# A change to a kernel

A Trainium2 kernel in raw Bass. Each change is traced through the code before it is run; then its result is given, and at the end why.

## The inputs

From the reference program:

~~~python
kernel_name = 'mk_conv_seq_d1_conv_nchw256_r4_f70084'
_drawn_inputs = setup_inputs
def setup_inputs(seed: int=0):
    np.random.seed(seed)
    _w = jnp.asarray
    def _rec_inputs():
        import jax
        import jax.numpy as jnp
        _gk = jax.random.key(seed)
        x = -0.0002091 + 1 * jax.random.normal(jax.random.fold_in(_gk, 1), (32, 64, 56, 56), jnp.float32)
        return x
    x = _rec_inputs()
    def _L0_conv_setup():
        import jax, jax.numpy as jnp
        import numpy as np
        EPS = 1e-05
        def _conv3x3(x, w, stride=1):
            return jax.lax.conv_general_dilated(x, w, window_strides=(stride, stride), padding=((1, 1), (1, 1)), dimension_numbers=('NCHW', 'OIHW', 'NCHW'))
        def _bn(x, gamma, beta, mean, var):
            inv = gamma * jax.lax.rsqrt(var + EPS)
            return x * inv[None, :, None, None] + (beta - mean * inv)[None, :, None, None]
        key = jax.random.key(seed)
        ks = jax.random.split(key, 11)
        N, C, H, W = (32, 64, 56, 56)
        x = jax.random.normal(ks[0], (N, C, H, W), dtype=jnp.float32)
        fan = C * 9
        w1 = jax.random.normal(ks[1], (C, C, 3, 3), dtype=jnp.float32) / np.sqrt(fan)
        w2 = jax.random.normal(ks[2], (C, C, 3, 3), dtype=jnp.float32) / np.sqrt(fan)
        g1 = jax.random.uniform(ks[3], (C,), dtype=jnp.float32, minval=0.5, maxval=1.5)
        b1 = jax.random.normal(ks[4], (C,), dtype=jnp.float32) * 0.1
        m1 = jax.random.normal(ks[5], (C,), dtype=jnp.float32) * 0.1
        v1 = jax.random.uniform(ks[6], (C,), dtype=jnp.float32, minval=0.5, maxval=1.5)
        g2 = jax.random.uniform(ks[7], (C,), dtype=jnp.float32, minval=0.5, maxval=1.5)
        b2 = jax.random.normal(ks[8], (C,), dtype=jnp.float32) * 0.1
        m2 = jax.random.normal(ks[9], (C,), dtype=jnp.float32) * 0.1
        v2 = jax.random.uniform(ks[10], (C,), dtype=jnp.float32, minval=0.5, maxval=1.5)
        return {'x': x, 'w1': w1, 'g1': g1, 'b1': b1, 'm1': m1, 'v1': v1, 'w2': w2, 'g2': g2, 'b2': b2, 'm2': m2, 'v2': v2}
    _L0_conv_all = _L0_conv_setup()
    _L0_conv_in = {k: v for k, v in _L0_conv_all.items() if k in ('w1', 'g1', 'b1', 'm1', 'v1', 'w2', 'g2', 'b2', 'm2', 'v2')}
    del _L0_conv_all
    return {'x': x, 'L0_conv_w1': _L0_conv_in['w1'], 'L0_conv_g1': _L0_conv_in['g1'], 'L0_conv_b1': _L0_conv_in['b1'], 'L0_conv_m1': _L0_conv_in['m1'], 'L0_conv_v1': _L0_conv_in['v1'], 'L0_conv_w2': _L0_conv_in['w2'], 'L0_conv_g2': _L0_conv_in['g2'], 'L0_conv_b2': _L0_conv_in['b2'], 'L0_conv_m2': _L0_conv_in['m2'], 'L0_conv_v2': _L0_conv_in['v2']}
def setup_inputs(seed=0):
    import zlib
    import numpy as np
    out = dict(_drawn_inputs(seed))
    spreads = {}
    factors = {}
    for name, (base, spread) in spreads.items():
        noise = np.random.default_rng([zlib.crc32(name.encode()), seed]).standard_normal(out[name].shape)
        drawn = base * np.exp(spread * noise) if base else spread * noise
        out[name] = jnp.asarray(drawn.astype(out[name].dtype))
    for name, factor in factors.items():
        out[name] = (out[name] * factor).astype(out[name].dtype)
    return out
~~~

## The kernel

This version passes the check below. Lines that stand in the diff are not repeated here, as marked.

~~~python
from contextlib import ExitStack
import concourse.bass as bass
from concourse import mybir
F32 = mybir.dt.float32
F32R = mybir.dt.float32r
ALU = mybir.AluOpType
ACT = mybir.ActivationFunctionType
EPS = 1e-5
XBUFS = 2
ROWS, COLUMNS = 56, 56
TBUFS = 4
OUTER = {1: {3: 0, 0: 1}, 2: {3: 0, 0: 1}}
WARM_UP = 5
EVEN, ODD, SUM_T1, SUM_T2 = range(4)
def residual_block(nc, x, w1, w2, params, out):
    N, _, C, _ = x.shape
    H, W = ROWS, COLUMNS
    P = 2 * C
# ... lines 19 to 57 stand in the diff
        psum = ctx.enter_context(nc.psum_tensor("psum", [P, 2, 4, 512], F32))
        x_in = [sem(f"x_in{i}") for i in range(XBUFS)]
        w_in = {1: sem("w1_in"), 2: sem("w2_in")}
        bn_in = sem("bn_in")
        mat_zeroed = sem("mat_zeroed")
        zeroed = sem("zeroed")
        bits_set = sem("bits_set")
        var_ready = sem("var_ready")
        std_ready = sem("std_ready")
        inv_ready = sem("inv_ready")
        bn_step = {1: sem("bn_step1"), 2: sem("bn_step2")}
        scale_ready = {1: sem("scale1_ready"), 2: sem("scale2_ready")}
        bias_ready = sem("bias_ready")
        prep = {1: sem("prep1"), 2: sem("prep2")}
        outer_taps = {1: sem("outer_taps1"), 2: sem("outer_taps2")}
# ... lines 73 to 84 stand in the diff
        joined = {1: sem("joined1"), 2: sem("joined2")}
        outer = {1: sem("outer1"), 2: sem("outer2")}
        hidden_ready = sem("hidden_ready")
        out_ready = sem("out_ready")
        stored = [sem("stored_a"), sem("stored_b")]
        x_rows = x.rearrange("n p c r -> n (p c) r")
        out_rows = out.rearrange("n p c s (h r) -> n (p c) h s r", h=2)
        hid_data = hidden[:, 0:2 * (HPLANE + 1)].rearrange("p (s r) -> p s r", s=2)[:, :, 0:NP * (WQ + 1)] \
            .rearrange("p s (r c) -> p s r c", c=WQ + 1)
        hid_cols = hidden[:, 0:2 * HPLANE].rearrange("p (s r) -> p s r", s=2)[:, :, 0:NP * (WQ + 1)] \
            .rearrange("p s (r c) -> p s r c", c=WQ + 1)
        def wait(eng, semaphore, value):
            if isinstance(value, int) and value <= 0:
                return
            eng.wait_ge(semaphore, value)
# ... lines 100 to 109 stand in the diff
        def there_is(s, image):
            return not isinstance(s, int) or 0 <= image < N
        X_BLOCKS = ((0, 0, 1, 0), (0, 1, 0, 0), (0, 1, 1, 1), (1, 0, 0, 1), (1, 0, 1, 2), (1, 1, 0, 2))
        HID_BLOCKS = ((0, 0, 0, 1), (0, 0, 1, 0), (0, 1, 0, 0), (1, 0, 1, 2), (1, 1, 0, 2), (1, 1, 1, 1))
        FILTERS = {"inner1": (1, slice(1, 3)), "outer1": (1, slice(0, 4, 3)), "all2": (2, slice(0, 4))}
        def chain(eng, semaphore):
            done = [0]
            def after(ins):
                done[0] += 1
                ins.then_inc(semaphore, 1)
                eng.wait_ge(semaphore, done[0])
            return after
        def double_inner_filters(eng, conv, after):
            w, g, total = w_raw[conv], g_t[conv], g_sum[conv]
            after(eng.tensor_tensor(total[:], w[:, :, 0, :], w[:, :, 2, :], ALU.add))
            eng.tensor_tensor(g[:, 1], total[:], w[:, :, 1, :], ALU.add)
            after(eng.tensor_tensor(g[:, 2], total[:], w[:, :, 1, :], ALU.subtract))
        def double_outer_filters(conv):
            nc.scalar.wait_ge(w_in[conv], 16)
            nc.scalar.activation(g_t[conv][:, 0], w_raw[conv][:, :, 0, :], ACT.Copy, scale=2.0)
            nc.scalar.activation(g_t[conv][:, 3], w_raw[conv][:, :, 2, :], ACT.Copy,
                                 scale=-2.0).then_inc(outer_taps[conv], 1)
        def fill_matrix(copy, which, blocks):
            conv, filters = FILTERS[which]
            for far, ki, mo, kh in blocks:
                half = slice(ki * C, ki * C + C)
                ins = copy(wmat[conv][half, filters, far, mo * C:mo * C + C], g_t[conv][half, filters, kh, :])
            ins.then_inc(mat_filled[which], 1)
        def scale_matrix(eng, which):
            conv, filters = FILTERS[which]
            eng.wait_ge(mat_filled[which], 1)
            eng.wait_ge(scale_ready[conv], 1)
            part = wmat[conv][:, filters].rearrange("p i f (s c) -> p i (f s) c", c=C)
            row = inv[:, 2 + (conv - 1) * C:2 + conv * C]
            scale = row.unsqueeze(1).unsqueeze(1).broadcast_to((P, part.shape[1], 4, C))
            eng.tensor_tensor(part, part, scale, ALU.mult).then_inc(mat_ready[which], 1)
        def high_weights(which):
            conv, part = FILTERS[which]
            nc.scalar.wait_ge(mat_ready[which], 1)
            nc.scalar.activation(w_hi[conv][:, part], wmat[conv][:, part], ACT.Copy).then_inc(whi_ready[which], 1)
        def low_weights(eng, which):
            conv, part = FILTERS[which]
            eng.wait_ge(whi_ready[which], 1)
            eng.tensor_tensor(w_lo[conv][:, part], wmat[conv][:, part], w_hi[conv][:, part].bitcast(F32),
                              ALU.subtract).then_inc(wlo_ready[which], 1)
        def newton_step(eng, after, part):
            after(eng.tensor_tensor(tmp[:, part], inv[:, part], inv[:, part], ALU.mult))
# ... lines 157 to 178 stand in the diff
        def load(eng, n, k):
            eng.dma_start(x_sb[:, k % XBUFS, :], x_rows[n]).then_inc(x_in[k % XBUFS], 16)
        block = ctx.enter_context(nc.Block())
        @block.sync
        def _(sp):
# ... lines 184 to 211 stand in the diff
            after(pool.tensor_tensor(inv[:, row], inv[:, row], bn[:, 8 + C:8 + 2 * C], ALU.mult))
            pool.tensor_scalar(inv[:, row], inv[:, row], 0.5, None, ALU.mult).then_inc(scale_ready[2], 1)
            scale_matrix(pool, "inner1")
            scale_matrix(pool, "outer1")
            after = chain(pool, prep[2])
# ... lines 217 to 229 stand in the diff
            nc.vector.reciprocal(inv[:, 2 + C:], inv[:, 2 + C:]).then_inc(inv_ready, 1)
            dve.wait_ge(inv_ready, 1)
            newton_step(dve, after, part)
            nc.vector.tensor_tensor(inv[:, 0:2], inv[:, 0:2], bn[:, 0:2], ALU.mult)
            after(nc.vector.tensor_tensor(inv[:, row], inv[:, row], bn[:, 8:8 + C], ALU.mult))
# ... lines 235 to 252 stand in the diff
                nc.vector.tensor_tensor(x_part(x_lo, k, places), full,
                                        x_part(x_hi, k, places).bitcast(F32),
                                        ALU.subtract).then_inc(xlo_ready[which], 1)
            def join(conv, n, half, before):
                r0, r1 = (HALF1, HALF2)[conv - 1][half]
                width = (r1 - r0) * WQ
                dve.wait_ge(z_ready[conv], 2 * n + half + 1)
                dve.wait_ge(inner[conv], 2 * (2 * n + half) + 2)
                wait(dve, *((hidden_ready if before[0] == 1 else out_ready), 2 * before[1] + half + 1))
                t1 = psum[:, half, SUM_T1, 0:width].unsqueeze(1).broadcast_to((P, 2, width))
                nc.vector.tensor_tensor(psum[:, half, EVEN:ODD + 1, 0:width], t1, z[:, half, :, 0:width],
                                        ALU.add).then_inc(joined[conv], 1)
# ... lines 265 to 277 stand in the diff
                nc.vector.tensor_tensor(t_outer[:, :, rows], hid_cols[:, :, rows, 0:WQ],
                                        hid_cols[:, :, rows, 1:WQ + 1], ALU.subtract).then_inc(th_ready["outer"], 1)
            def split_hidden(which, n, b, half=None):
                full, hi, lo = hidden_parts(which, b, half)
                dve.wait_ge(hhi_ready[which], n + 1 + (half or 0))
                nc.vector.tensor_tensor(lo, full, hi.bitcast(F32), ALU.subtract).then_inc(hlo_ready[which], 1)
            def step(s, k):
                ahead, now, last = there_is(s, s + 1), there_is(s, s), there_is(s, s - 1)
                ka, kl = (k + 1) % 4, (k + 3) % 4
                if is_step(s, N):
# ... lines 288 to 300 stand in the diff
                if there_is(s, s - 2):
                    join(2, s - 2, 1, before_conv2(s - 2))
                if last:
                    sum_hidden(s - 1)
                    difference_hidden(s - 1)
# ... lines 306 to 321 stand in the diff
                    low_weights(dve, "inner1")
                if ahead:
                    split_x("inner", s + 1, ka)
                if last:
                    join(2, s - 1, 0, before_conv2(s - 1))
                if is_step(s, -1):
                    low_weights(dve, "outer1")
                if ahead:
                    split_x("outer", s + 1, ka)
# ... lines 331 to 337 stand in the diff
            act.wait_ge(var_ready, 1)
            nc.scalar.activation(inv[:], var[:], ACT.Sqrt).then_inc(std_ready, 1)
            def copy(to, taps):
                return nc.scalar.activation(to, taps, ACT.Copy)
            double_outer_filters(1)
            act.wait_ge(outer_taps[1], 1)
            act.wait_ge(mat_zeroed, 1)
            fill_matrix(copy, "outer1", X_BLOCKS)
            double_outer_filters(2)
# ... lines 347 to 353 stand in the diff
                j0, j1 = HALF2[half]
                width = (j1 - j0) * WQ
# ... lines 356 to 369 stand in the diff
                width = (r1 - r0) * WQ
                act.wait_ge(inner[conv], 2 * (2 * n + half) + 1)
                t2 = psum[:, half, SUM_T2, 0:width]
                nc.scalar.activation(z[:, half, 0, 0:width], t2, ACT.Identity, bias=bias[:, conv - 1:conv])
                nc.scalar.activation(z[:, half, 1, 0:width], t2, ACT.Identity, bias=bias[:, conv - 1:conv],
                                     scale=-1.0).then_inc(z_ready[conv], 1)
            def relu(rows, pairs, sums):
                return nc.scalar.activation(hid_data[rows, :, pairs, 0:WQ], sums[rows], ACT.Relu)
            def relu_hidden(n, half):
                k0, k1 = HALF1[half]
                act.wait_ge(outer[1], 2 * n + half + 1)
                wait(act, th_ready["outer"], n)
                src = psum[:, half, EVEN:ODD + 1, 0:(k1 - k0) * WQ].rearrange("p s (r q) -> p s r q", q=WQ)
                if half == 0:
                    relu(slice(0, C), 0, src[:, :, 0, :])
                    relu(slice(0, P), slice(1, k1), src[:, :, 1:, :]).then_inc(hidden_ready, 1)
                else:
                    end = k1 - k0 - 1
                    relu(slice(C, P), NP - 1, src[:, :, end, :])
                    relu(slice(0, P), slice(k0, NP - 1), src[:, :, 0:end, :]).then_inc(hidden_ready, 1)
            def relu_out(n, half):
                j0, j1 = HALF2[half]
                act.wait_ge(outer[2], 2 * n + half + 1)
                wait(act, stored[half], 16 * n)
                nc.scalar.activation(out_sb[:, half], psum[:, half, EVEN:ODD + 1, 0:(j1 - j0) * WQ],
                                     ACT.Relu).then_inc(out_ready, 1)
            def step(s, k):
                ahead, now, last = there_is(s, s + 1), there_is(s, s), there_is(s, s - 1)
# ... lines 398 to 409 stand in the diff
                    copy_sum(2, N - 1, 1)
                    return
                if is_step(s, 0):
                    act.wait_ge(prep[2], 2)
                    act.wait_ge(outer_taps[2], 1)
# ... lines 415 to 427 stand in the diff
                    copy_sum(1, s, 1)
                if last:
                    residual(s - 1, kl, 0)
                if there_is(s, s - 2):
                    relu_out(s - 2, 1)
                if last:
                    high_hidden("outer", s - 1, kl % 2)
                    copy_sum(2, s - 1, 0)
                    residual(s - 1, kl, 1)
                if is_step(s, 0):
                    high_weights("all2")
                if ahead:
                    high_x("inner", s + 1, ka)
                if is_step(s, -1):
                    high_weights("outer1")
                if now:
                    relu_hidden(s, 0)
                if ahead:
                    high_x("outer", s + 1, ka)
                if last:
                    copy_sum(2, s - 1, 1)
            run(act, step)
        @block.tensor
        def _(pe):
            def sum_products(conv, half, i, bank, passes, onto):
                r0, r1 = (HALF1, HALF2)[conv - 1][half]
                width = (r1 - r0) * WQ
                whole = 1 - half if conv == 1 else 0
# ... lines 456 to 493 stand in the diff
                                     start=True, stop=True).then_inc(bits_set, 1)
            for _ in range(WARM_UP):
                nc.tensor.matmul(psum[:, 1, ODD, 0:MAXN], hidden[:, 0:P], hidden[:, 0:MAXN],
                                 start=True, stop=True).then_inc(bits_set, 1)
            pe.wait_ge(wlo_ready["inner1"], 1)
            def step(s, k):
                now, last, store = there_is(s, s), there_is(s, s - 1), there_is(s, s - 2)
                if is_step(s, N):
                    for half in range(2):
                        outer_products(2, N - 2, k % 2, half)
                        inner_products_2(N - 1, half, half)
                    return
                for half in range(2):
                    if now:
                        pe.wait_ge(xlo_ready["inner"], s + 1)
                        wait(pe, joined[2], 2 * (s - 2) + half + 1)
                        for i, bank in ((2, SUM_T2), (1, SUM_T1)):
                            sum_products(1, half, i, bank, passes_of(1, i, k % 2), False).then_inc(inner[1], 1)
                    if store:
                        pe.wait_ge(hlo_ready["outer"], s if is_step(s, N + 1) else s - 1)
                        outer_products(2, s - 2, k % 2, half)
                if is_step(s, 1):
                    pe.wait_ge(wlo_ready["all2"], 1)
                for half in range(2):
                    if last:
                        inner_products_2(s - 1, half)
                    if is_step(s, 0):
                        pe.wait_ge(wlo_ready["outer1"], 1)
                    if now:
                        pe.wait_ge(xlo_ready["outer"], s + 1)
                        outer_products(1, s, k % 2, half)
            run(pe, step)
def kernel(**inputs):
    import numpy as np
    import concourse.bacc as bacc
    from concourse.bass_utils import run_bass_kernel_spmd
    given = {name: np.asarray(a) for name, a in inputs.items()}
    batch, channels, height, width = given["x"].shape
    planes = np.transpose(given["x"].reshape(batch, channels, height // 2, 2, width // 2, 2), (0, 3, 1, 5, 2, 4))
    even = np.pad(planes[:, :, :, 0], ((0, 0),) * 4 + ((0, 1),)).reshape(batch, 2, channels, -1)
    odd = np.pad(planes[:, :, :, 1], ((0, 0),) * 4 + ((1, 0),)).reshape(batch, 2, channels, -1)
    between = ((0, 0),) * 3
    arrays = {"x": np.concatenate([np.pad(even, between + ((0, 1),)), np.pad(odd, between + ((0, 3),))], axis=3)}
    for layer in (1, 2):
        w = np.transpose(given[f"L0_conv_w{layer}"], (1, 2, 3, 0))
        arrays[f"w{layer}"] = np.ascontiguousarray(np.concatenate([w, w]))
    columns = np.stack([given[f"L0_conv_{name}{layer}"] for name in "gvbm" for layer in (1, 2)], axis=1)
    columns = np.concatenate([columns, columns])
    row = np.concatenate([given[f"L0_conv_{name}{layer}"] for name in "gv" for layer in (1, 2)])
    arrays["params"] = np.concatenate([columns, np.broadcast_to(row, (len(columns), len(row)))], axis=1)
    nc = bacc.Bacc("TRN2", target_bir_lowering=False, num_devices=1)
    dram = {name: nc.dram_tensor(f"{name}_dram", a.shape, mybir.dt.from_np(a.dtype), kind="ExternalInput").ap()
             for name, a in arrays.items()}
    out = nc.dram_tensor("out_dram", (batch, 2, channels, 2, height * width // 4), F32, kind="ExternalOutput").ap()
    residual_block(nc, dram["x"], dram["w1"], dram["w2"], dram["params"], out)
    result = run_bass_kernel_spmd(nc, [{f"{name}_dram": a for name, a in arrays.items()}], core_ids=[0])
    found = result.results[0]["out_dram"].reshape(batch, 2, channels, 2, height // 2, width // 2)
    return np.ascontiguousarray(np.transpose(found, (0, 2, 4, 1, 5, 3))).reshape(batch, channels, height, width)
~~~

## The check

Each version is built for the chip and then run in the instruction-level simulator with its race detector on. The run must end, and the outputs must be finite and agree with the reference within bounds. A version can fail by a data race, a semaphore race, a deadlock, NaN or inf, wrong values, a read of memory that it has not written, or a refusal by the build. The simulator fills memory that was never written with NaN and refuses most reads of bytes that still belong to an earlier tile. The race detector takes semaphore waits and drains, with what follows from them, as order. Queue order serves between TensorE's matmuls and transposes, except in the row-tile case below; on another engine it does not order a compute instruction's write after an earlier compute instruction's read, whatever the distance. It also counts as data races, when nothing orders them, two engines on one PSUM bank and 32-partition quadrant, reads included; two matmuls from different row tiles of one tiling mode into one bank and quadrant; and two Pool instructions in which different Q7 cores both read or both write the same 16 partitions, the cores being counted from each operand's start partition. A wait on an engine's compute instruction covers its earlier compute instructions. Most reads of SBUF or PSUM bytes last written under another tensor's name are refused, padding included.

## Change 1, to the kernel above

~~~diff
--- before.py
+++ after.py
@@ -19,39 +19,44 @@
     NQ = H // 2
     NP = NQ + 1
     WQ = W // 2
-    assert P == 128 and N % 4 == 0
+    assert P == 128 and N % 4 == 0 and N > 8
     HALF1 = ((0, (NP + 1) // 2), ((NP + 1) // 2, NP))
     HALF2 = ((0, NQ // 2), (NQ // 2, NQ))
     MAXN = HALF1[0][1] * WQ
     HPLANE = NP * (WQ + 1) + 1
     XPLANE = NQ * (WQ + 1) + 1
+    RUN = NQ * (WQ + 1)
     with ExitStack() as ctx:
         def sb(name, shape, dt=F32):
             return ctx.enter_context(nc.sbuf_tensor(name, shape, dt))
         def sem(name):
             return ctx.enter_context(nc.semaphore(name))
         x_sb = sb("x_sb", [P, XBUFS, 2 * (XPLANE + 1)])
-        x_outer = sb("x_outer", [P, 2, NQ, WQ])
-        x_inner = sb("x_inner", [P, TBUFS, 2, NQ, WQ])
-        x_hi = sb("x_hi", [P, 2, 4, NQ + 2, WQ], F32R)
-        x_lo = sb("x_lo", [P, 2, 4, NQ + 2, WQ], F32R)
+        x_outer = sb("x_outer", [P, 2, 2, RUN])
+        x_inner = sb("x_inner", [P, TBUFS, 2, RUN])
+        x_hi = sb("x_hi", [P, 2, 4, NQ, WQ], F32R)
+        x_lo = sb("x_lo", [P, 2, 4, NQ, WQ], F32R)
         hidden = sb("hidden", [P, 2 * (HPLANE + 1)])
         t_inner = sb("t_inner", [P, 2, NP, WQ])
         t_outer = sb("t_outer", [P, 2, NP, WQ])
-        t1_hi = sb("t1_hi", [P, NP, WQ], F32R)
-        t1_lo = sb("t1_lo", [P, NP, WQ], F32R)
+        ti_hi = sb("ti_hi", [P, 2, NP, WQ], F32R)
+        ti_lo = sb("ti_lo", [P, 2, NP, WQ], F32R)
         h_hi = sb("h_hi", [P, 2, 2, NP, WQ], F32R)
         h_lo = sb("h_lo", [P, 2, 2, NP, WQ], F32R)
         z = sb("z", [P, 2, 2, MAXN])
         out_sb = sb("out_sb", [P, 2, 2, (NQ // 2) * WQ])
-        w_raw = {1: sb("w1_raw", [P, 3, 3, C]), 2: sb("w2_raw", [P, 3, 3, C])}
+        spare = {1: z[:].rearrange("p h s r -> p (h s r)"), 2: out_sb[:].rearrange("p h s r -> p (h s r)")}
+        def scratch(conv, at, kinds):
+            size = kinds * 3 * C
+            return spare[conv][:, at:at + size].rearrange("p (k h c) -> p k h c", k=kinds, h=3)
+        w_raw = {conv: scratch(conv, 0, 3) for conv in (1, 2)}
         bn = sb("bn", [P, 8 + 4 * C])
         var = sb("var", [P, 2 + 2 * C])
         inv = sb("inv", [P, 2 + 2 * C])
         tmp = sb("tmp", [P, 2 + 2 * C])
         bias = sb("bias", [P, 2])
-        g_t = {1: sb("g1_t", [P, 4, 3, C]), 2: sb("g2_t", [P, 4, 3, C])}
-        g_sum = {1: sb("g1_sum", [P, 3, C]), 2: sb("g2_sum", [P, 3, C])}
+        g_t = {conv: scratch(conv, 9 * C, 4) for conv in (1, 2)}
+        g_sum = {conv: scratch(conv, 21 * C, 1)[:, 0] for conv in (1, 2)}
         wmat = {1: sb("w1_mat", [P, 4, 2, P]), 2: sb("w2_mat", [P, 4, 2, P])}
         w_hi = {1: sb("w1_hi", [P, 4, 2, P], F32R), 2: sb("w2_hi", [P, 4, 2, P], F32R)}
         w_lo = {1: sb("w1_lo", [P, 4, 2, P], F32R), 2: sb("w2_lo", [P, 4, 2, P], F32R)}
@@ -73,12 +78,14 @@
         sets = ("inner1", "outer1", "all2")
         mat_filled, mat_ready, whi_ready, wlo_ready = (
             {which: sem(f"{what}_{which}") for which in sets} for what in ("filled", "mat", "whi", "wlo"))
-        tx_ready = {"inner": sem("tx_inner"), "outer": sem("tx_outer")}
+        negated = {"inner": sem("negated_inner"), "outer": sem("negated_outer")}
+        even_in = [sem(f"even_in{i}") for i in range(2)]
+        tx_ready = {which: [sem(f"tx_{which}{i}") for i in range(2)] for which in ("inner", "outer")}
         xhi_ready = {"inner": sem("xhi_inner"), "outer": sem("xhi_outer")}
         xlo_ready = {"inner": sem("xlo_inner"), "outer": sem("xlo_outer")}
-        th_ready = {"t1": sem("th_t1"), "t2": sem("th_t2"), "outer": sem("th_outer")}
-        hhi_ready = {"t1": sem("hhi_t1"), "outer": sem("hhi_outer")}
-        hlo_ready = {"t1": sem("hlo_t1"), "outer": sem("hlo_outer")}
+        th_ready = {"inner": sem("th_inner"), "outer": sem("th_outer")}
+        hhi_ready = {"inner": sem("hhi_inner"), "outer": sem("hhi_outer")}
+        hlo_ready = {"inner": sem("hlo_inner"), "outer": sem("hlo_outer")}
         inner = {1: sem("inner1"), 2: sem("inner2")}
         z_ready = {1: sem("z1_ready"), 2: sem("z2_ready")}
         res_ready = sem("res_ready")
@@ -100,10 +107,10 @@
         def run(eng, step):
             for s in (-1, 0, 1):
                 step(s, s % 4)
-            with eng.Fori(0, (N - 4) // 4) as turn:
+            with eng.Fori(0, (N - 8) // 4) as turn:
                 for k in range(4):
                     step(turn * 4 + (2 + k), (2 + k) % 4)
-            for s in range(N - 2, N + 2):
+            for s in range(N - 6, N + 2):
                 step(s, s % 4)
         def is_step(s, number):
             return isinstance(s, int) and s == number
@@ -157,22 +164,21 @@
             after(eng.tensor_tensor(tmp[:, part], tmp[:, part], var[:, part], ALU.mult))
             after(eng.tensor_scalar(tmp[:, part], tmp[:, part], -0.5, 1.5, ALU.mult, ALU.add))
             after(eng.tensor_tensor(inv[:, part], inv[:, part], tmp[:, part], ALU.mult))
-        def x_planes(k, step):
-            cells = x_sb[:, k % XBUFS, 0:2 * step].rearrange("p (s r) -> p s r", s=2)
-            return cells[:, :, 0:NQ * (WQ + 1)].rearrange("p s (j c) -> p s j c", c=WQ + 1)
-        def x_columns(k, parity):
-            return x_planes(k, XPLANE + 1)[:, parity, :, 0:WQ]
+        def runs(cells, first, step):
+            return cells[:, first:first + 2 * step].rearrange("p (s r) -> p s r", s=2)[:, :, 0:RUN]
         def x_full(which, k):
-            full, places = (x_outer[:], slice(0, 2)) if which == "outer" else (x_inner[:, k], slice(2, 4))
-            return full.rearrange("p s j q -> p s (j q)"), places
+            full, places = (x_outer[:, k % 2], slice(0, 2)) if which == "outer" else (x_inner[:, k], slice(2, 4))
+            return full.rearrange("p s (j c) -> p s j c", c=WQ + 1)[:, :, :, 0:WQ], places
         def x_part(t, k, places):
-            return t[:, k % 2, places, 1:NQ + 1, :].rearrange("p s j q -> p s (j q)")
+            return t[:, k % 2, places]
+        def until(n, k):
+            return (n - k % 2) * 8 + 16
         def hidden_rows(half):
             return slice(0, NP) if half is None else slice(*HALF1[half])
         def hidden_parts(which, b, half=None):
             rows = hidden_rows(half)
-            if which == "t1":
-                return t_inner[:, 0, rows], t1_hi[:, rows], t1_lo[:, rows]
+            if which == "inner":
+                return t_inner[:, :, rows], ti_hi[:, :, rows], ti_lo[:, :, rows]
             return t_outer[:, :, rows], h_hi[:, b, :, rows], h_lo[:, b, :, rows]
         def before_conv2(n):
             return (2, n - 1) if isinstance(n, int) and n == N - 1 else (1, n + 1)
@@ -184,28 +190,46 @@
             def store(n, half):
                 wait(sp, out_ready, 2 * n + half + 1)
                 sp.dma_start(out_rows[n][:, half], out_sb[:, half]).then_inc(stored[half], 16)
+            def load_even(n, k):
+                sp.dma_start(x_inner[:, k, 0], x_rows[n][:, 0:RUN]).then_inc(even_in[k % 2], 16)
             sp.dma_start(bn[:], params).then_inc(bn_in, 16)
             load(sp, 0, 0)
-            sp.dma_start(w_raw[2][:], w2).then_inc(w_in[2], 16)
+            load_even(0, 0)
+            sp.dma_start(w_raw[2], w2).then_inc(w_in[2], 16)
+            load(sp, 1, 1)
+            load_even(1, 1)
+            sp.wait_ge(negated["outer"], 1)
+            load(sp, 2, 2)
+            load_even(2, 2)
             def step(s, k):
-                if not isinstance(s, int) or s + 2 < N:
-                    wait(sp, tx_ready["outer"], s + 3 - XBUFS)
-                    load(sp, s + 2, k + 2)
+                if not isinstance(s, int) or s + 4 < N:
+                    wait(sp, negated["outer"], s + 3)
+                    load(sp, s + 4, k + 4)
                 if there_is(s, s - 2):
                     store(s - 2, 0)
                     store(s - 2, 1)
+                if not isinstance(s, int) or 0 <= s < N - 3:
+                    wait(sp, res_ready, 2 * s)
+                    load_even(s + 3, (k + 3) % 4)
             run(sp, step)
             for half in range(2):
                 sp.wait_ge(stored[half], 16 * N)
         @block.gpsimd
         def _(pool):
             nc.gpsimd.memset(wmat[1][:], 0.0).then_inc(mat_zeroed, 1)
-            for t in (x_hi, x_lo):
-                for b in range(2):
-                    for row in (0, NQ + 1):
-                        nc.gpsimd.memset(t[:, b, :, row, :].bitcast(F32), 0.0).then_inc(zeroed, 1)
             nc.gpsimd.memset(hidden[:], 0.0).then_inc(zeroed, 1)
             nc.gpsimd.memset(wmat[2][:], 0.0).then_inc(mat_zeroed, 1)
+            def add_inner(n, k):
+                pool.wait_ge(even_in[k % 2], until(n, k))
+                pool.wait_ge(negated["inner"], n + 1)
+                odd = x_rows[n][:, XPLANE + 1:XPLANE + 1 + RUN].unsqueeze(1).broadcast_to((P, 2, RUN))
+                pool.dma_start(x_inner[:, k], odd, accum_op=ALU.add).then_inc(tx_ready["inner"][k % 2], 16)
+            def add_outer(n, k):
+                pool.wait_ge(negated["outer"], n + 1)
+                pool.dma_start(x_outer[:, k % 2], runs(x_rows[n], 0, XPLANE),
+                               accum_op=ALU.add).then_inc(tx_ready["outer"][k % 2], 16)
+            add_inner(0, 0)
+            add_outer(0, 0)
             after, row = chain(pool, bn_step[2]), slice(2 + C, 2 + 2 * C)
             pool.wait_ge(inv_ready, 2)
             newton_step(pool, after, row)
@@ -217,13 +241,29 @@
             pool.wait_ge(w_in[2], 16)
             double_inner_filters(pool, 2, after)
             scale_matrix(pool, "all2")
-            low_weights(pool, "all2")
+            def step(s, k):
+                if is_step(s, 0):
+                    low_weights(pool, "all2")
+                if there_is(s, s + 2):
+                    add_inner(s + 2, (k + 2) % 4)
+                    add_outer(s + 2, (k + 2) % 4)
+            run(pool, step)
         @block.vector
         def _(dve):
             dve.wait_ge(w_in[1], 16)
             double_inner_filters(dve, 1, chain(dve, prep[1]))
             dve.wait_ge(mat_zeroed, 1)
             fill_matrix(nc.vector.tensor_copy, "inner1", X_BLOCKS)
+            def negate_x(n, k):
+                dve.wait_ge(x_in[k % XBUFS], until(n, k))
+                wait(dve, res_ready, 2 * (n - TBUFS) + 2)
+                cells = x_sb[:, k % XBUFS]
+                nc.vector.tensor_scalar(x_inner[:, k, 1], cells[:, 0:RUN], -1.0, None,
+                                        ALU.mult).then_inc(negated["inner"], 1)
+                wait(dve, xlo_ready["outer"], n - 1)
+                nc.vector.tensor_scalar(x_outer[:, k % 2], runs(cells, 1, XPLANE), -1.0, None,
+                                        ALU.mult).then_inc(negated["outer"], 1)
+            negate_x(0, 0)
             after, part, row = chain(dve, bn_step[1]), slice(0, 2 + C), slice(2, 2 + C)
             dve.wait_ge(std_ready, 1)
             nc.vector.reciprocal(inv[:, part], inv[:, part]).then_inc(inv_ready, 1)
@@ -235,18 +275,6 @@
             nc.vector.tensor_scalar(inv[:, row], inv[:, row], 0.5, None, ALU.mult).then_inc(scale_ready[1], 1)
             after(nc.vector.tensor_tensor(bias[:], bn[:, 6:8], inv[:, 0:2], ALU.mult))
             nc.vector.tensor_tensor(bias[:], bn[:, 4:6], bias[:], ALU.subtract).then_inc(bias_ready, 1)
-            def sum_x(n, k):
-                dve.wait_ge(x_in[k % XBUFS], (n - k % XBUFS) * (16 // XBUFS) + 16)
-                wait(dve, res_ready, 2 * (n - TBUFS) + 2)
-                nc.vector.tensor_tensor(x_inner[:, k, 0], x_columns(k, 0), x_columns(k, 1), ALU.add)
-            def difference_x(n, k):
-                nc.vector.tensor_tensor(x_inner[:, k, 1], x_columns(k, 1), x_columns(k, 0),
-                                        ALU.subtract).then_inc(tx_ready["inner"], 1)
-            def outer_x(n, k):
-                wait(dve, xlo_ready["outer"], n)
-                cells = x_planes(k, XPLANE)
-                nc.vector.tensor_tensor(x_outer[:], cells[:, :, :, 0:WQ], cells[:, :, :, 1:WQ + 1],
-                                        ALU.subtract).then_inc(tx_ready["outer"], 1)
             def split_x(which, n, k):
                 full, places = x_full(which, k)
                 dve.wait_ge(xhi_ready[which], n + 1)
@@ -265,13 +293,13 @@
             def sum_hidden(n, half=None):
                 rows = hidden_rows(half)
                 dve.wait_ge(hidden_ready, 2 * n + (2 if half is None else half + 1))
-                wait(dve, inner[2], 4 * n)
+                wait(dve, hlo_ready["inner"], n)
                 nc.vector.tensor_tensor(t_inner[:, 0, rows], hid_data[:, 0, rows, 0:WQ], hid_data[:, 1, rows, 0:WQ],
-                                        ALU.add).then_inc(th_ready["t1"], 1)
+                                        ALU.add)
             def difference_hidden(n, half=None):
                 rows = hidden_rows(half)
                 nc.vector.tensor_tensor(t_inner[:, 1, rows], hid_data[:, 1, rows, 0:WQ], hid_data[:, 0, rows, 0:WQ],
-                                        ALU.subtract).then_inc(th_ready["t2"], 1)
+                                        ALU.subtract).then_inc(th_ready["inner"], 1)
             def outer_hidden(n, half=None):
                 rows = hidden_rows(half)
                 wait(dve, hlo_ready["outer"], n)
@@ -288,13 +316,13 @@
                     sum_hidden(N - 1, 0)
                     difference_hidden(N - 1, 0)
                     outer_hidden(N - 1, 0)
+                    split_hidden("inner", N - 1, kl % 2, 0)
                     sum_hidden(N - 1, 1)
+                    difference_hidden(N - 1, 1)
                     join(2, N - 2, 1, before_conv2(N - 2))
-                    split_hidden("t1", N - 1, kl % 2, 0)
                     split_hidden("outer", N - 1, kl % 2, 0)
                     outer_hidden(N - 1, 1)
-                    difference_hidden(N - 1, 1)
-                    split_hidden("t1", N - 1, kl % 2, 1)
+                    split_hidden("inner", N - 1, kl % 2, 1)
                     join(2, N - 1, 0, before_conv2(N - 1))
                     split_hidden("outer", N - 1, kl % 2, 1)
                     return
@@ -306,16 +334,12 @@
                     outer_hidden(s - 1)
                 if now:
                     join(1, s, 0, (2, s - 2))
-                if ahead:
-                    sum_x(s + 1, ka)
-                if last:
-                    split_hidden("t1", s - 1, kl % 2)
-                if ahead:
-                    difference_x(s + 1, ka)
+                if there_is(s, s + 2):
+                    negate_x(s + 2, (k + 2) % 4)
+                if last:
+                    split_hidden("inner", s - 1, kl % 2)
                 if now:
                     join(1, s, 1, (2, s - 2))
-                if ahead:
-                    outer_x(s + 1, ka)
                 if last:
                     split_hidden("outer", s - 1, kl % 2)
                 if is_step(s, -1):
@@ -331,7 +355,7 @@
             run(dve, step)
         @block.scalar
         def _(act):
-            act.dma_start(w_raw[1][:], w1).then_inc(w_in[1], 16)
+            act.dma_start(w_raw[1], w1).then_inc(w_in[1], 16)
             act.wait_ge(bn_in, 16)
             nc.scalar.activation(var[:, 0:2], bn[:, 2:4], ACT.Copy, bias=EPS)
             nc.scalar.activation(var[:, 2:], bn[:, 8 + 2 * C:], ACT.Copy, bias=EPS).then_inc(var_ready, 1)
@@ -347,7 +371,7 @@
             high_weights("inner1")
             def high_x(which, n, k):
                 full, places = x_full(which, k)
-                act.wait_ge(tx_ready[which], n + 1)
+                act.wait_ge(tx_ready[which][k % 2], until(n, k))
                 wait(act, outer[1], 2 * (n - 1))
                 nc.scalar.activation(x_part(x_hi, k, places), full, ACT.Copy).then_inc(xhi_ready[which], 1)
             def residual(n, k, half):
@@ -356,14 +380,13 @@
                 before = before_conv2(n)
                 act.wait_ge(joined[before[0]], 2 * before[1] + half + 1)
                 for i, bank, share in ((0, SUM_T1, 0.5), (1, SUM_T2, -0.5)):
-                    ins = nc.scalar.activation(psum[:, half, bank, 0:width],
-                                               x_inner[:, k, i, j0:j1, :].rearrange("p j q -> p (j q)"),
-                                               ACT.Copy, scale=share)
+                    ins = nc.scalar.activation(psum[:, half, bank, 0:width].rearrange("p (j q) -> p j q", q=WQ),
+                                               x_full("inner", k)[0][:, i, j0:j1], ACT.Copy, scale=share)
                 ins.then_inc(res_ready, 1)
             def high_hidden(which, n, b, half=None):
                 full, hi, _ = hidden_parts(which, b, half)
                 act.wait_ge(th_ready[which], n + 1 + (half or 0))
-                wait(act, *((inner[2], 4 * n) if which == "t1" else (outer[2], 2 * (n - 1))))
+                wait(act, *((inner[2], 4 * n) if which == "inner" else (outer[2], 2 * (n - 1))))
                 nc.scalar.activation(hi, full, ACT.Copy).then_inc(hhi_ready[which], 1)
             def copy_sum(conv, n, half):
                 r0, r1 = (HALF1, HALF2)[conv - 1][half]
@@ -398,12 +421,12 @@
                 ka, kl = (k + 1) % 4, (k + 3) % 4
                 if is_step(s, N):
                     residual(N - 1, kl, 0)
-                    high_hidden("t1", N - 1, kl % 2, 0)
+                    high_hidden("inner", N - 1, kl % 2, 0)
                     relu_hidden(N - 1, 1)
                     high_hidden("outer", N - 1, kl % 2, 0)
                     relu_out(N - 2, 0)
                     copy_sum(2, N - 1, 0)
-                    high_hidden("t1", N - 1, kl % 2, 1)
+                    high_hidden("inner", N - 1, kl % 2, 1)
                     residual(N - 1, kl, 1)
                     high_hidden("outer", N - 1, kl % 2, 1)
                     relu_out(N - 2, 1)
@@ -415,13 +438,13 @@
                     act.wait_ge(mat_zeroed, 2)
                     fill_matrix(copy, "all2", HID_BLOCKS)
                     act.wait_ge(bias_ready, 1)
-                    act.wait_ge(zeroed, 9)
+                    act.wait_ge(zeroed, 1)
                 if last:
                     relu_hidden(s - 1, 1)
                 if now:
                     copy_sum(1, s, 0)
                 if last:
-                    high_hidden("t1", s - 1, kl % 2)
+                    high_hidden("inner", s - 1, kl % 2)
                 if there_is(s, s - 2):
                     relu_out(s - 2, 0)
                 if now:
@@ -456,38 +479,37 @@
                 todo = [(far, t, w) for far in (whole, 1 - whole) for t, w in passes]
                 for at, (far, t, w) in enumerate(todo):
                     j0, j1 = r0 + far, r1 + far
+                    skipped = 0
                     if conv == 1:
-                        j0, j1 = max(j0, 1), min(j1, NQ + 1)
+                        skipped = max(1 - j0, 0)
+                        j0, j1 = max(j0, 1) - 1, min(j1, NQ + 1) - 1
                     moving = t[:, j0:j1, :].rearrange("p r q -> p (r q)")
-                    first = (j0 - far - r0) * WQ
+                    first = skipped * WQ
                     ins = nc.tensor.matmul(psum[:, half, bank, first:first + (j1 - j0) * WQ],
                                            w[:, i, far, :], moving,
                                            start=not onto and at == 0, stop=at == len(todo) - 1,
                                            skip_group_check=onto)
                 return ins
             def passes_of(conv, i, b):
-                if (conv, i) == (2, 2):
-                    return ((t_inner[:, 1], wmat[2]),)
                 if conv == 1:
                     place = (OUTER[1] | {1: 2, 2: 3})[i]
                     hi, lo = x_hi[:, b, place], x_lo[:, b, place]
-                elif i == 1:
-                    hi, lo = t1_hi, t1_lo
+                elif i in (1, 2):
+                    hi, lo = ti_hi[:, i - 1], ti_lo[:, i - 1]
                 else:
                     hi, lo = h_hi[:, b, OUTER[2][i]], h_lo[:, b, OUTER[2][i]]
                 return (hi, w_hi[conv]), (hi, w_lo[conv]), (lo, w_hi[conv])
             def inner_products_2(n, half, more=0):
-                pe.wait_ge(th_ready["t2"], n + 1 + more)
+                pe.wait_ge(hlo_ready["inner"], n + 1 + more)
                 pe.wait_ge(res_ready, 2 * n + half + 1)
                 sum_products(2, half, 2, SUM_T2, passes_of(2, 2, 0), True).then_inc(inner[2], 1)
-                pe.wait_ge(hlo_ready["t1"], n + 1 + more)
                 sum_products(2, half, 1, SUM_T1, passes_of(2, 1, 0), True).then_inc(inner[2], 1)
             def outer_products(conv, n, b, half):
                 pe.wait_ge(joined[conv], 2 * n + half + 1)
                 for i, bank in ((0, EVEN), (3, ODD)):
                     ins = sum_products(conv, half, i, bank, passes_of(conv, i, b), True)
                 ins.then_inc(outer[conv], 1)
-            pe.wait_ge(zeroed, 9)
+            pe.wait_ge(zeroed, 1)
             for half in range(2):
                 for bank in (EVEN, ODD):
                     nc.tensor.matmul(psum[:, half, bank, 0:MAXN], hidden[:, 0:P], hidden[:, 0:MAXN],
~~~

### Trace

1. Hunks in order.
- Allocation: x_outer and x_inner become padded runs (RUN = 28·29 = 812), with x_outer doubled. x_hi and x_lo lose their border rows. t1_hi/lo become ti_hi/lo with two planes. w_raw, g_t and g_sum become views of z (conv 1) and out_sb (conv 2).
- Semaphores: negated, even_in and per-slot tx_ready are new; "t1"/"t2" merge into "inner".
- run: loop of (N−8)/4 turns, tail from N−6.
- Helpers: runs, x_full, x_part, until, hidden_parts.
- SP: load_even, three loads up front, load of s+4, load_even of s+3.
- Pool: border memsets removed; add_inner and add_outer are accumulate DMAs; a step loop.
- DVE: negate_x replaces sum_x, difference_x, outer_x; hidden waits changed; tail reordered.
- ACT: high_x, residual, high_hidden, `zeroed` 9 to 1.
- PE: row indices, passes_of, inner_products_2, `zeroed` 9 to 1.

2. Does the scratch fit? C = 64, NP = 29, MAXN = 15·28 = 420, so z holds 2·2·420 = 1680 floats. out_sb holds 2·2·14·28 = 1568. w_raw takes 0..576, g_t 576..1344, g_sum 1344..1536. Both fit. The views belong to z and out_sb, so no byte is read under another tensor's name.

3. SBUF total in floats: x_sb 2·1628 = 3256, x_outer 3248, x_inner 6496, x_hi + x_lo 12544, hidden 1686, t_inner + t_outer 3248, ti 3248, h 6496, z 1680, out_sb 1568, bn 264, var/inv/tmp 390, bias 2, six weight tensors 6144. The sum is 50270 floats, 201080 bytes, 196.4 KiB. The Trainium skill ("SBUF — State Buffer") gives about 208 KiB usable, which leaves 11 KiB.

4. Loop cover: 6 turns give s = 2..25 and the tail 26..33. In the loop `not isinstance(s, int)` is always true; the highest load is image 29. At s = 26, 27 images 30, 31 load, and s = 28 fails `s + 4 < N`. load_even covers 0..2 up front, then s = 0..28 gives 3..31. negate_x and the adds cover image 0 up front and 1..31 at s = −1..29. Every image is issued once.

5. Are z's weight bytes read before copy_sum overwrites them? copy_sum(1,0,0) waits `inner[1]` ≥ 1, behind PE's `wlo_ready["inner1"]`, which follows mat_filled["inner1"], DVE's last read of g_t[1], w_raw[1] and g_sum[1]. ACT's own reads, double_outer_filters(1) and fill "outer1", precede high_weights("inner1") on ACT. wlo_ready["inner1"] follows whi_ready["inner1"], which covers those earlier ACT instructions. That chain closes the question.

6. out_sb: relu_out(0,0) at step 2 waits `outer[2]` ≥ 1, behind `pe.wait_ge(wlo_ready["all2"], 1)` at step 1. That comes from Pool's low_weights, after whi, mat_ready and mat_filled["all2"]. ACT's fill and Pool's double_inner_filters are both behind it. Ordered.

7. x_sb reuse. Loads of images 0 and 1 fill slots 0 and 1. Image 2 waits `negated["outer"]` ≥ 1, the last read of slot 0, which covers the earlier negate on DVE. Image s+4 waits s+3, which is negate of image s+2 in the same slot: s = −1 waits 2, image 1. One load per slot semaphore is in flight. until gives (0,0) = 16, (1,1) = 16, (2,2) = 32, (31,3) = 256, matching the counts.

8. x_inner slot k, plane 0: load_even(s+3) overwrites image s−1 after `res_ready` ≥ 2s. residual(n,h) brings res_ready to 2n+h+1, so 2s is residual(s−1,1), which on ACT follows high_x("inner", s−1). DVE's split_x("inner", s−1) precedes join(1,s,·), which residual waits on through `joined`. At s = 0 slot 3 is fresh. Plane 1: negate_x(n) waits 2(n−4)+2, and DVE's own split read is covered through the same chain. add_inner waits both `even_in` and `negated["inner"]`, so the accumulate follows both writers.

9. Can even_in be met by different increments? even_in[0] receives load_even(0) and load_even(2). Pool waits `even_in[0]` ≥ 16 in add_inner(0,0). On SP the lines between the two DMAs are `sp.wait_ge(negated["outer"], 1)` and plain DMA issues. negated["outer"] = 1 comes from negate_x(0,0), which waits `x_in[0]` ≥ 16 and earlier on w_in[1], prep[1], mat_zeroed. None of these depends on load_even(0) completing or on Pool's wait. load_even(0) is issued after load 0, and the Trainium skill ("DMA: Bandwidth & Descriptors") states that completion is not FIFO per issuing engine. It also warns that with two DMAs in flight on one semaphore, the later one's increments can fill the count. So load_even(2) may be issued with load_even(0) unfinished, and the wait for 16 is ambiguous.

10. even_in[1] is shared in the same way: load_even(1), then load_even(3) at step 0, where `wait(sp, res_ready, 0)` emits nothing. SP has waited `negated["outer"]` ≥ 3, a DVE chain. negate_x(2) at step 0 waits `xlo_ready["outer"]` ≥ 1, which follows only add_outer(0). Pool's wait for 16 in add_inner(1) is not behind it. Later images close: load_even(s+3) waits on residual(s−1,1), behind join(1,s,1); SP's negated ≥ s+3 follows DVE's split_x("inner", s+1) in step s... that split comes after negate_x(s+2) in program order, but residual(s−1,·) follows high_x("inner", s) only, so image s+1's consumption is again not plainly ordered. The first pair suffices.

11. tx_ready slots: add_inner(n+2) follows negate(n+2) at DVE step n, after split_x("inner", n) at step n−1, which follows ACT's wait on the slot. add_outer(n+2) follows `xlo_ready["outer"]` ≥ n+1. Those waits see one DMA only. x_outer reuse closes on the same line.

12. Values. Plane 0 is even + odd (offset XPLANE+1 = 814), plane 1 is −even + odd, as before. Outer: −runs(1) + runs(0) with step 813, reaching index 1627 of 1628. PE conv 1, half 0, far 0: skipped 1, rows 0..14, first 28. Half 1, far 1: j0 = 16, j1 = 30, rows 15..28. Both match the old rows shifted by one. Accumulate is issued from GpSimd, the legal queue; the broadcast is on the source.

13. Removed memsets: `zeroed` now has one increment, and both waits are 1. t_inner rewrite waits `hlo_ready["inner"]` ≥ n; ti_hi waits `inner[2]` ≥ 4n and ti_lo follows through hhi. Tail order at step N: split half 0 waits hhi ≥ 32, high_hidden waits th ≥ 32, already issued; residual(31,0) needs joined[2] ≥ 61 from step 31. No cycle appears in the printed lines.

14. Weighing. Space, values and the aliasing close. The unordered pair load_even(0) and load_even(2) on even_in[0], against Pool's wait for 16, holds on every schedule and is met in the prologue. A derived data race on x_inner[:, 0, 0] would come after it. The forecast is a semaphore race.

Verdict before the run: it fails with a semaphore race (chance of passing: 14 in 100).

### Result

The version failed with a semaphore race.

~~~text
SemaphoreRace: SP (I-60) increments semaphore 134:even_in0 from 16 to 32 and is not ordered after Pool (I-259)'s wait for it >= 16, which can be met by SP (I-54) (incremented it to 16) and also by this update: on hardware the wait may pass after either.
~~~

## Trying a fix

Steps 9 and 10 found it: `load_even(2, 2)` (SP I-60) can raise `even_in0` while Pool I-259 still waits there for `load_even(0, 0)` (I-54). Each `x_inner` slot needs its own counter; its next load already waits on `res_ready`, behind Pool's earlier wait.

~~~diff
--- before.py
+++ after.py
@@ -80,5 +80,5 @@
             {which: sem(f"{what}_{which}") for which in sets} for what in ("filled", "mat", "whi", "wlo"))
         negated = {"inner": sem("negated_inner"), "outer": sem("negated_outer")}
-        even_in = [sem(f"even_in{i}") for i in range(2)]
+        even_in = [sem(f"even_in{i}") for i in range(TBUFS)]
         tx_ready = {which: [sem(f"tx_{which}{i}") for i in range(2)] for which in ("inner", "outer")}
         xhi_ready = {"inner": sem("xhi_inner"), "outer": sem("xhi_outer")}
@@ -192,5 +192,5 @@
                 sp.dma_start(out_rows[n][:, half], out_sb[:, half]).then_inc(stored[half], 16)
             def load_even(n, k):
-                sp.dma_start(x_inner[:, k, 0], x_rows[n][:, 0:RUN]).then_inc(even_in[k % 2], 16)
+                sp.dma_start(x_inner[:, k, 0], x_rows[n][:, 0:RUN]).then_inc(even_in[k], 16)
             sp.dma_start(bn[:], params).then_inc(bn_in, 16)
             load(sp, 0, 0)
@@ -221,5 +221,5 @@
             nc.gpsimd.memset(wmat[2][:], 0.0).then_inc(mat_zeroed, 1)
             def add_inner(n, k):
-                pool.wait_ge(even_in[k % 2], until(n, k))
+                pool.wait_ge(even_in[k], (n - k) * (16 // TBUFS) + 16)
                 pool.wait_ge(negated["inner"], n + 1)
                 odd = x_rows[n][:, XPLANE + 1:XPLANE + 1 + RUN].unsqueeze(1).broadcast_to((P, 2, RUN))
~~~

Image n+4 reuses a counter only after `res_ready` reaches 2n+2. That residual follows `high_x("inner", n)`, which waits for the accumulate Pool issued after its own wait, so one load per counter is open. Counts are 16 for images 0 to 3 and 128 for 28 to 31. Two more semaphores are a small cost. The remaining risk is a fault the first hid, in the accumulate DMAs or left-out lines. Chance of passing: 82 in 100.

The patched version passed the check.

The pass confirms that a semaphore per `x_inner` slot removes the race; the patched version was not run on a chip. It cures the fault and adds no wait, so the prefetch keeps its reach; the price is two semaphores. The same three lines give images 1 and 3 separate counters. `x_in` and `tx_ready` keep two each and need no change. No line was tested alone. The try's "needs its own counter" is too strong: with two counters, a wait that puts each `load_even` after Pool's wait for the previous load on the same counter would also meet the rule. The "left-out lines" it names as a risk do not exist, for every line that the listing marks stands in the diff of change 1.

## Why change 1 failed

The rule is settled: an increment that a wait did not count must be ordered after that wait or after the increments it counted. Before the change, each reload of `x_sb` waited on `tx_ready["outer"]`, raised by DVE after its own wait on `x_in`. `load_even` for image n+2 had no such link to Pool's wait for image n on the same semaphore. On a chip (not run), the accumulate could start before the even plane has landed.

The trace in hindsight. Step 9 decided it. Step 8's last clause, "so the accumulate follows both writers", is false for the failing version: the wait on `even_in` can be met with the help of a later DMA's increments, so it does not place the accumulate after `load_even`.

Step 10: "Later images close" is false, and was half withdrawn there. With two semaphores no printed wait orders `load_even(s + 3, ...)` after Pool's wait for image s+1, at any s from 0 to 28. "follows only add_outer(0)" is false: it also follows `add_inner(0, 0)`, through `high_x("inner", 0)`; Pool's wait for 16 in add_inner(1) is still not behind it.

Step 12: "reaching index 1627" is false. 1627 is the slice's stop; the last element read is 1 + 813 + 811 = 1625.

The patched version keeps the allocation, aliasing, indices and tail order. Its pass bears out, in the simulator, the conclusions of steps 5 to 7, 11 and 13, and step 8's order for slot reuse.

To carry over. When a change adds prefetch DMAs that share a completion semaphore, find for each semaphore the wait that puts the next DMA's issue after the consumer's wait for the previous one, or after the increments that this wait counts, starting with the loads issued before the loop. Compare the number of semaphores with the number of buffer slots that can be in flight.
